# A change to a kernel

A Trainium2 kernel in raw Bass. Each change is traced through the code before it is run; then its result is given, and at the end why.

## The inputs

From the reference program:

~~~python
kernel_name = 'mk_adaln_ffn_d4_seqx_r8_c55d27'
~~~

The reference program's inputs, by name, type and shape:

~~~text
x: float32 [64, 32, 512]
itok_B_3_7: int32 [64]
itok_B_2_6: int32 [64]
itok_Bx16_0_63: int32 [64, 16]
itok_B_207_1644: int32 [64]
itok_B_0_30: int32 [64]
L0_cond_weight: float32 [8, 512, 512]
L0_ffn_gate_w: float32 [512, 8]
L0_ffn_up_w: float32 [512, 1024]
L0_ffn_down_w: float32 [1024, 512]
L0_ffn_fc1_w: float32 [512, 256]
L0_ffn_fc2_w: float32 [256, 512]
L0_ffn_expert_w: float32 [256, 256]
L0_ffn_ln_gamma: float32 [512]
L0_ffn_ln_beta: float32 [512]
L1_cond_W_gate: float32 [1376, 512]
L1_cond_W_up: float32 [1376, 512]
L1_cond_W_down: float32 [512, 1376]
L1_cond_A_gate: float32 [1, 16, 16, 512]
L1_cond_B_gate: float32 [1, 16, 1376, 16]
L1_cond_A_up: float32 [1, 16, 16, 512]
L1_cond_B_up: float32 [1, 16, 1376, 16]
L1_cond_A_down: float32 [1, 16, 16, 1376]
L1_cond_B_down: float32 [1, 16, 512, 16]
L1_ffn_W_base: float32 [512, 512]
L1_ffn_b_base: float32 [512]
L1_ffn_W_gate: float32 [8, 512]
L1_ffn_W_thr: float32 [1, 512]
L1_ffn_b_thr: float32 [1]
L1_ffn_A: float32 [8, 16, 512]
L1_ffn_B: float32 [8, 512, 16]
L2_cond_Wq: float32 [4096, 512]
L2_cond_Wk: float32 [1024, 512]
L2_cond_Wv: float32 [1024, 512]
L2_cond_Wo: float32 [512, 4096]
L2_cond_q_norm_w: float32 [128]
L2_cond_k_norm_w: float32 [128]
L2_cond_k_cache: float32 [64, 32, 8, 128]
L2_cond_v_cache: float32 [64, 32, 8, 128]
L2_ffn_W_base: float32 [512, 512]
L2_ffn_b_base: float32 [512]
L2_ffn_W_router: float32 [8, 512]
L2_ffn_A: float32 [8, 16, 512]
L2_ffn_B: float32 [8, 512, 16]
L3_cond_weights: float32 [32, 32, 32]
L3_ffn_W: float32 [512, 512]
L3_ffn_bias: float32 [512]
L3_ffn_A: float32 [16, 16, 512]
L3_ffn_Bf: float32 [16, 512, 16]
L3_ffn_coeffs: float32 [16]
L3_ffn_scales: float32 [16]
~~~

## The kernel

This version passes the check below. Parts that the changes do not touch are left out, as marked.

~~~python
from contextlib import ExitStack
import itertools
import numpy as np
import concourse.bass as bass
from concourse import mybir
F32 = mybir.dt.float32
F32R = mybir.dt.float32r
I32 = mybir.dt.int32
U32 = mybir.dt.uint32
ALU = mybir.AluOpType
ACT = mybir.ActivationFunctionType
AX = mybir.AxisListType.X
P = 128
NT = 16
NB = 64
D = 512
FT = 11
SCALE = 1.0 / float(np.sqrt(128))
S_ = slice(None)
class Stage:
    def __init__(self, nc, name):
        self.nc, self.name = nc, name
        self.mem, self.marks = ExitStack(), ExitStack()
        self.sems = []
    def sb(self, name, shape, dt=F32):
        return self.mem.enter_context(self.nc.sbuf_tensor(f"{self.name}_{name}", shape, dt))
    def ps(self, name, shape):
        return self.mem.enter_context(self.nc.psum_tensor(f"{self.name}_{name}", shape, F32))
    def pair(self, name, shape):
        return self.sb(name + "H", shape, F32R), self.sb(name + "L", shape, F32R)
    def sem(self, name):
        s = self.marks.enter_context(self.nc.semaphore(f"{self.name}_{name}"))
        self.sems.append(s)
        return s
    def slots(self, name, n, shape, dt=F32, each=1, sems=None, bufs=None):
        return Slots(self, name, n, shape, dt, each, sems, bufs)
    def const(self, name, shape, dt=F32):
        return self.sb(name, shape, dt), self.sem(name)
    def clear(self, sp):
        for s in self.sems:
            sp.sem_clear(s)
class Slots:
    def __init__(self, st, name, n, shape, dt, each, sems, bufs):
        self.n, self.each = n, each
        self.bufs = bufs or [st.sb(f"{name}{i}", shape, dt) for i in range(n)]
        self.sems = sems or [st.sem(f"{name}{i}") for i in range(n)]
    def __getitem__(self, k):
        return self.bufs[k % self.n]
    def sem(self, k):
        return self.sems[k % self.n]
    def at(self, k, part=None):
        return 16 * (self.each * (k // self.n) + (part or self.each))
    def landed(self, k, part=None):
        return self.sem(k), self.at(k, part)
class Chain:
    def __init__(self, sem):
        self.sem, self.n = sem, 0
    def mark(self):
        self.n += 1
        return self.sem, 1
    def last(self):
        return self.sem, self.n
class Weights:
    def __init__(self, st, n, cols, tiles, name="stage", pooled=True, own=0, bufs=None, sems=None):
        self.tiles, self.pooled, self.own = tiles, pooled, own
        self.raw = st.slots(name, n, [P, cols], bufs=bufs, sems=sems)
        self.hi, self.lo_v, self.lo_g = st.sem(name + "_hi"), st.sem(name + "_lov"), st.sem(name + "_log")
# ... lines 68 to 86 left out
    def fetch(self, sp, k):
        if k >= self.raw.n:
            self.ready(sp, k - self.raw.n)
        sp.dma_start(self.view(k), self.tiles[k][2]).then_inc(self.raw.sem(k), 16)
    def high(self, act, k):
        act.wait_ge(self.raw.sem(k), self.raw.at(k))
        act.activation(self.tiles[k][0], self.view(k), ACT.Copy).then_inc(self.hi, 1)
    def low(self, e, k):
        h, l, _ = self.tiles[k]
        e.wait_ge(self.hi, k + 1)
        e.tensor_tensor(l, self.view(k), h.bitcast(F32), ALU.subtract).then_inc(self.lo_g if self.by_pool(k) else self.lo_v, 1)
class Front:
    def __init__(self, st, src, ident, ahead, dst, banks, sems=None, name="front", first=0, bufs=None):
        self.src, self.ident, self.dst, self.first = src, ident, dst, first
        self.nat = st.slots(name + "_nat", ahead, [P, D], sems=sems, bufs=bufs)
        self.ps = [b[:, :].rearrange("p (a n) -> p a n", a=4) for b in banks]
        self.turned, self.hi, self.lo = st.sem(name + "_turned"), st.sem(name + "_hi"), st.sem(name + "_lo")
    def fetch(self, sp, t):
        z = t - self.first
        if z >= self.nat.n:
            sp.wait_ge(self.turned, z - self.nat.n + 1)
        sp.dma_start(self.nat[z][:, :], self.src[t * P:(t + 1) * P, :]).then_inc(self.nat.sem(z), 16)
# ... lines 109 to 121 left out
    def high(self, act, t):
        act.wait_ge(self.turned, t - self.first + 1)
        act.activation(self.dst(t)[0], self.ps[t % 2][:, :, :], ACT.Copy).then_inc(self.hi, 1)
    def low(self, dve, t):
        h, l = self.dst(t)
        dve.wait_ge(self.hi, t - self.first + 1)
        dve.tensor_tensor(l, self.ps[t % 2][:, :, :], h.bitcast(F32), ALU.subtract).then_inc(self.lo, 1)
# ... lines 129 to 136 left out
def keep_busy(pe, out, turn, n):
    for _ in range(n):
        pe.matmul(out, turn, turn, start=True, stop=True)
def low_part(e, pair, src):
    return e.tensor_tensor(pair[1], src, pair[0].bitcast(F32), ALU.subtract)
def fetch_base(sp, S, A, kind, k):
    sp.dma_start(S["quarters"][k].rearrange("p (a n) -> p a n", a=1), rows_of(A[f"base{kind}"], k, 1)).then_inc(S["base_in"][kind][k], 16)
def rows_of(ap, k0, kn):
    return ap.rearrange("(k p) o -> p k o", p=P)[:, k0:k0 + kn, :]
def row_bc(ap, n):
# ... lines 147 to 156 stand in the diff
    y = st.slots("y", 2, None, bufs=S["quarters"][0:2])
    idr, idr_in = st.const("idr", [NB, NB], I32)
    idc, idc_in = st.const("idc", [NB, 1], I32)
# ... lines 160 to 162 left out
    val = st.sb("val", [NB, 8])
# ... lines 164 to 168 left out
    banks = [st.ps(f"ps{i}", [P, D]) for i in range(8)]
    x_in = [st.sem(f"x_in{k}") for k in range(4)]
    w_in = [st.sem(f"w_in{q}") for q in range(16)]
    w_hi, w_lo = st.sem("w_hi"), st.sem("w_lo")
# ... lines 173 to 178 stand in the diff
        return t[:, :, 32 * j:32 * j + 32]
    with nc.Block() as block:
        @block.sync
        def _(sp):
            sp.dma_start(idr[:, :], A["ids0"].rearrange("(a n) -> a n", a=1).broadcast_to([NB, NB])).then_inc(idr_in, 16)
            sp.dma_start(idc[:, :], A["ids0"].rearrange("(n a) -> n a", a=1)).then_inc(idc_in, 16)
            sp.dma_start(iota[:, :], A["iota544"][0:NB, 0:NL]).then_inc(iota_in, 16)
            sp.dma_start(icol[:, :], A["icol"][0:NB, :]).then_inc(icol_in, 16)
# ... lines 187 to 202 stand in the diff
            def high(s):
                if s >= NG:
                    return
                if s >= NX:
                    act.wait_ge(mm, s - NX + 1)
                if s % 2 == 0:
                    act.reg_load(r[0:min(8, NL - 4 * s)], src[0:1, 4 * s:min(4 * s + 8, NL)])
                for j in range(4):
                    v = act.snap(r[4 * (s % 2) + j], min_val=0, max_val=NB - 1)
                    act.activation(lane(xm[s % NX][0], j), xs[:, :, bass.ds(v * 32, 32)], ACT.Copy).then_inc(x_hi, 1)
            def weights(k):
# ... lines 214 to 230 stand in the diff
            steps = Chain(step)
            def low(s):
                if s >= NG:
                    return
                if s % 2 == 0:
                    dve.reg_load(r[0:min(8, NL - 4 * s)], src[0:1, 4 * s:min(4 * s + 8, NL)])
                for j in range(4):
                    v = dve.snap(r[4 * (s % 2) + j], min_val=0, max_val=NB - 1)
                    h, l = (lane(z, j) for z in xm[s % NX])
                    dve.wait_ge(x_hi, 4 * s + j + 1)
                    dve.tensor_tensor(l, xs[:, :, bass.ds(v * 32, 32)], h.bitcast(F32), ALU.subtract).then_inc(x_lo, 1)
            def weights(k):
                for q in range(4 * k, 4 * k + 4):
                    dve.wait_ge(w_hi, q + 1)
                    dve.tensor_tensor(w_tile(W[1], q), w_tile(W[1], q).bitcast(F32), w_tile(W[0], q).bitcast(F32), ALU.subtract).then_inc(w_lo, 1)
            def evict(s):
# ... lines 247 to 249 left out
                dve.tensor_copy(y[s][:, :], banks[s % 8][:, :]).then_inc(copied, 1)
            for z in (idr_in, idc_in, iota_in, icol_in):
                dve.wait_ge(z, 16)
            dve.tensor_copy(row[:, 0:NB], idr[:, :]).then_inc(*steps.mark())
            dve.tensor_copy(val[:, 1:2], idc[:, :]).then_inc(*steps.mark())
            dve.wait_ge(*steps.last())
            dve.scalar_tensor_tensor(row[:, 0:NB], row[:, 0:NB], 64.0, iota[:, 0:NB], ALU.mult, ALU.add).then_inc(*steps.mark())
            dve.scalar_tensor_tensor(val[:, 3:4], val[:, 1:2], 64.0, icol[:, :], ALU.mult, ALU.add).then_inc(*steps.mark())
            dve.wait_ge(*steps.last())
            dve.tensor_scalar(row[:, 0:NB], row[:, 0:NB], val[:, 3:4], None, ALU.is_lt).then_inc(*steps.mark())
# ... lines 260 to 266 stand in the diff
            dve.tensor_scalar(m4[:, :], m4[:, :], val[:, 5:6], None, ALU.mult).then_inc(placed, 1)
            dve.wait_ge(tab_mm, 1)
            dve.tensor_copy(src[:, :], banks[7][0:1, 0:NL]).then_inc(tabled, 1)
# ... lines 270 to 280 stand in the diff
                evict(s)
                low(s + NX)
        @block.tensor
        def _(pe):
# ... lines 285 to 288 left out
            pe.matmul(banks[7][:, 0:NL], icol[:, 0:1].broadcast_to([NB, P]), row[:, :], start=True, stop=True)
            pe.matmul(banks[7][:, P:P + NL], val[:, 1:2].broadcast_to([NB, P]), row[:, :], start=True, stop=True)
            pe.matmul(banks[7][:, 256:256 + NT], m4[:, :], m16[:, :], start=True, stop=True).then_inc(tab_mm, 1)
            pe.wait_ge(tabled, 3)
            def matrices(s0, n):
                pe.reg_load(r[0:n], mat[0:1, s0:s0 + n])
                return [pe.snap(r[m], min_val=0, max_val=7) * D for m in range(n)]
            def group(s, k, passes, first=False, last=False):
                at = own[s % 8] + k * 8 * D
                for m in passes:
                    a, z = xm[s % NX][m == 1], W[m == 2]
                    i = pe.matmul(banks[s % 8][:, :], a[:, k, :], z[:, :, :, :].rearrange("p k a n -> p (k a n)")[:, bass.ds(at, D)],
# ... lines 301 to 313 stand in the diff
                    if k == 3:
                        i.then_inc(mm, 1)
            for s in range(8, NG):
                pe.wait_ge(x_lo, 4 * s + 4)
                pe.wait_ge(copied, s - 7)
                if s % 8 == 0:
                    own = matrices(s, min(8, NG - s))
# ... lines 321 to 324 left out
    S["y0_stores"] = y, NG
    return st
class Lead:
# ... lines 328 to 338 stand in the diff
        self.banks = [mem.enter_context(S["nc"].psum_tensor(f"bank{i}", [P, D], F32)) for i in range(8)]
        flat = self.up[0][:, :, :].rearrange("p a n -> p (a n)")
        self.aw = flat.rearrange("p (a n) -> p a n", a=16)
        rest = self.up[1][:, :, :].rearrange("p a n -> p (a n)")
        self.base = [[tuple(room[:, 512 * (4 * f + 2 * m + z):512 * (4 * f + 2 * m + z) + 512].rearrange("p (k n) -> p k n", k=4)
                            for z in range(2)) for m in range(2)] for room in (rest, self.y0) for f in range(2)]
        self.ast = self.mix[:, 0:2048].rearrange("p (a n) -> p a n", a=16)
        self.nat = [self.mix[:, 2048 + 512 * i:2560 + 512 * i].bitcast(F32) for i in range(2)]
        self.first = [[self.banks[6], self.banks[7]], [self.banks[4], self.banks[5]]]
        self.inner = self.banks[1]
# ... lines 349 to 354 left out
def l0_ffn(nc, A, S, before):
    st = Stage(nc, "l0f")
    ident, ident_in = S["ident"]
    lead = S["lead"]
    up, fc1 = lead.up, lead.fc1
    down = st.pair("down", [P, 8, D])
    ex = [lead.mix[:, 2048 + 512 * z:2560 + 512 * z].rearrange("p (k n) -> p k n", k=2) for z in range(2)]
    fc2 = [lead.mix[:, 1024 * z:1024 * z + 1024].rearrange("p (k n) -> p k n", k=2) for z in range(2)]
    gw = st.sb("gw", [P, 4, 16], F32R)
    rows = st.sb("rows", [P, P])
    yT = [[lead.y0[:, 2048 * z:2048 * z + 2048].rearrange("p (k n) -> p k n", k=4) for z in range(2)], st.pair("yT1", [P, 4, D])]
# ... lines 366 to 370 left out
    bet, bet_in = st.const("bet", [P, D])
    def part(pair, name, k0, kn):
        return *sl(pair, S_, slice(k0, k0 + kn), S_), rows_of(A[name], k0, kn)
# ... lines 374 to 380 stand in the diff
    halves = (slice(0, P), slice(P, 256))
    w2 = Weights(st, 2, D, [(*lead.base[f][m], A[n][f].rearrange("p (k n) -> p k n", k=4))
                            for f in (2, 3, 0, 1) for m, n in enumerate(("wgT", "wuT"))] +
                 [(lead.aw[:, 8 * m:8 * m + 4, h], lead.aw[:, 8 * m + 4:8 * m + 8, h], rows_of(A[n], 0, 4)[:, :, h])
                  for m, n in enumerate(("agT", "auT")) for h in halves], name="stage2", pooled=False, bufs=front.nat.bufs[2:4])
    tokens = Front(st, S["x1"], ident, 2, lambda t: sl(fc1, S_, S_, slice(t * P, (t + 1) * P)), lead.banks[6:8],
                   name="tokens", bufs=front.nat.bufs[0:2])
# ... lines 388 to 395 left out
        st.sem(n) for n in ("fc_mm", "lat_hi", "lat_lo", "gate_mm", "rows_set", "row_copied", "row_turned", "logit", "top", "pair_sum"))
# ... lines 397 to 423 left out
    def bank(cb, i):
        return pw[(22 * cb + i) % 6]
# ... lines 426 to 433 stand in the diff
            sp.dma_start(bet[:, :], row_bc(A["beta"], D)).then_inc(bet_in, 16)
            def x_tile(tt):
# ... lines 436 to 439 left out
            def lead_in(tt):
                if tt == 9:
                    sp.wait_ge(front.turned, NT)
# ... lines 443 to 446 left out
                if tt == 10:
# ... lines 448 to 450 left out
                    sp.reg_load(r8, lead.ids[0:1, 0:8])
# ... lines 452 to 463 left out
            sp.dma_start(lead.ids[:, :], A["ids1"].rearrange("(a n) -> a n", a=1)).then_inc(ids1_in, 16)
            sp.dma_start(lead.bm[:, :], A["bmask"]).then_inc(bm_in, 16)
# ... lines 466 to 481 left out
        def _(pool):
            pool.memset(half[:, 0:1], -0.5).then_inc(half_set, 1)
            pool.memset(rows[:, :], 0.0).then_inc(rows_set, 1)
            for k in range(y_uses - 2, y_uses):
# ... lines 486 to 492 stand in the diff
                w.low(pool, k)
            pool.wait_ge(half_set, 1)
            pool.wait_ge(gam_in, 16)
            pool.wait_ge(bet_in, 16)
            for tt in range(NT):
                if tt in (0, 4):
                    for t in range(8 + tt, 12 + tt):
                        front.gather(pool, t, S["lanes"])
# ... lines 501 to 506 left out
                pool.tensor_tensor(h[:, :], h[:, :], gam[:, :], ALU.mult).then_inc(scaled, 1)
                pool.wait_ge(scaled, tt + 1)
# ... lines 509 to 519 stand in the diff
                    act.wait_ge(up_mm, i + 1)
                    if i >= 2:
                        act.wait_ge(h_lo, i - 1)
# ... lines 523 to 527 left out
                    if cb == 0:
                        for k in extra(m):
                            w.high(act, k)
                        if m >= 6:
                            z = m - 6
                            act.wait_ge(ex_mm, z + 1)
                            act.activation(exf[0][:, z, :], front.ps[z][:, :, :].rearrange("p a n -> p (a n)"), ACT.Copy).then_inc(ex_hi, 1)
# ... lines 535 to 566 left out
        def _(dve):
            def lead_stack():
                dve.wait_ge(ids1_in, 16)
                dve.wait_ge(ex_mm, 2)
                r = [dve.alloc_register(f"dvelead{m}") for m in range(8)]
                dve.reg_load(r, lead.ids[0:1, 0:8])
                w2.ready_to(dve, 11)
# ... lines 574 to 584 stand in the diff
                    dve.wait_ge(relu, i + 1)
                    r = rb[i % 2][:, :]
                    dve.scalar_tensor_tensor(r, bank(cb, m)[:, :], 0.0, r, ALU.max, ALU.mult).then_inc(squared, 1)
                    dve.wait_ge(h_hi, i + 1)
                    low_part(dve, sl(hT, S_, m, S_), r).then_inc(h_lo, 1)
                    if cb == 0:
# ... lines 591 to 593 left out
                        if m >= 6:
                            z = m - 6
                            dve.wait_ge(ex_hi, z + 1)
                            low_part(dve, sl(exf, S_, z, S_), front.ps[z][:, :, :].rearrange("p a n -> p (a n)")).then_inc(ex_lo, 1)
# ... lines 598 to 610 left out
                for t in range(4):
# ... lines 612 to 629 left out
                    dve.scalar_tensor_tensor(h, bank(cb, 12 + 3 * t)[:, :], s[:, 8:9], h, ALU.mult, ALU.add).then_inc(summed, 1)
# ... lines 631 to 637 left out
                    dve.tensor_scalar(h, h, s[:, 16:17], s[:, 19:20], ALU.subtract, ALU.mult).then_inc(normed, 1)
                    if tt == NT - 1:
# ... lines 640 to 642 left out
                        dve.tensor_tensor(h, h, gam[:, :], ALU.mult).then_inc(scaled, 1)
                        dve.wait_ge(scaled, tt + 1)
                        dve.tensor_tensor(h, h, bet[:, :], ALU.add).then_inc(shifted, 1)
                    dve.wait_ge(shifted, tt + 1)
                    dve.wait_ge(*xr.landed(tt, 1))
# ... lines 648 to 654 stand in the diff
                y = yT[cb % 2]
                pe.wait_ge(front.lo, 4 * cb + 4)
                if cb == 0:
                    w.ready_to(pe, 3)
                for m in range(8):
                    bank_free(pe, 22 * cb + m)
                    mm3(pe, bank(cb, m)[:, :], [(sl(up, S_, k, slice(m * P, (m + 1) * P)), sl(y, S_, k, S_)) for k in range(4)]).then_inc(up_mm, 1)
                    if cb == 0 and m == 5:
                        w.ready_to(pe, 5)
                        for z in range(2):
                            out = front.ps[z][:, :, :].rearrange("p a n -> p (a n)")
# ... lines 666 to 686 left out
                pe.transpose(bank(cb, 13)[:, 0:P], rows[:, :], ident[:, :]).then_inc(row_turned, 1)
                for t in range(4):
# ... lines 689 to 694 left out
                    mm3(pe, bank(cb, 11 + 3 * t)[:, :], [(sl(hT, S_, k, c), sl(down, S_, k, S_)) for k in range(8)]).then_inc(down_mm, 1)
# ... lines 696 to 715 left out
def l1_up(nc, A, S, before):
    st = Stage(nc, "l1u")
    ident, _ = S["ident"]
    C, NC = 256, 8
    lead = S["lead"]
# ... lines 721 to 723 left out
    raw = st.slots("raw", 2, None, each=16, sems=S["rows_in"], bufs=[lead.rows, st.sb("rows1", [P, 2, FT * P])])
# ... lines 725 to 729 left out
    pw = lead.banks[0:6]
# ... lines 731 to 737 left out
    front = Front(st, S["x1"], ident, 2, lambda t: sl(xT[t // 2 % 2], S_, S_, slice(t % 2 * P, (t % 2 + 1) * P)),
# ... lines 739 to 741 left out
    steps = [(c, f) for c in range(NC) for f in range(FT)]
# ... lines 743 to 772 left out
    with nc.Block() as block:
# ... lines 774 to 848 left out
        def _(dve):
# ... lines 850 to 859 left out
            def lora(c):
                for m in range(2):
# ... lines 862 to 865 left out
                    dve.tensor_tensor(tmp[m][:, :], bank("t", c, m), bm[:, :], ALU.mult).then_inc(masked, 1)
# ... lines 867 to 877 left out
            for n, (c, f) in enumerate(steps):
# ... lines 879 to 883 left out
                dve.scalar_tensor_tensor(h, h, 1.0, bank("g", c, f), ALU.add, ALU.mult).then_inc(gated, 1)
# ... lines 885 to 888 left out
                dve.scalar_tensor_tensor(ac[n][:, :], h, 0.5, bank("u", c, f), ALU.mult, ALU.mult).then_inc(made, 1)
# ... lines 890 to 895 left out
        def _(pe):
            def lora(c):
                pe.wait_ge(stacked, 8 * c)
                pe.wait_ge(front.lo, 2 * c)
# ... lines 900 to 907 left out
            def low_rank(c, f):
# ... lines 909 to 911 left out
                for m, (kind, mark) in enumerate((("g", gate_mm), ("u", up_mm))):
                    mm3(pe, bank(kind, c, f), [(sl(bs, S_, m, slice(f * P, (f + 1) * P)), sl(tp[c % 2], S_, m, S_))],
                        start=False).then_inc(mark, 1)
# ... lines 915 to 933 left out
def l1_down(nc, A, S, before):
    st = Stage(nc, "l1d")
# ... lines 936 to 943 left out
    pw = [st.ps(f"pw{i}", [P, D]) for i in range(8)]
    tmp = [st.sb(f"tmp{i}", [P, C]) for i in range(2)]
    raw = st.slots("r", 4, None, bufs=S["quarters"][2:4] + [st.sb(f"r{i}", [P, D]) for i in (2, 3)], sems=S["act_in"])
# ... lines 947 to 953 left out
    w = Weights(st, 4, None, [t for z in zip(base_tiles, lora_tiles) for t in z] +
                [(*sl(ahead.gates, S_, slice(k, k + 2), S_), rows_of(A[ahead.src], k, 2)) for k in (0, 2)], pooled=False,
                bufs=S["quarters"][0:2] + [st.sb(f"stage{i}", [P, D]) for i in (2, 3)], sems=S["wd_in"])
# ... lines 957 to 971 left out
    with nc.Block() as block:
        @block.sync
        def _(sp):
            r = [sp.alloc_register(f"spdn{m}") for m in range(8)]
            def fetch_outputs():
                for n in range(4):
                    sp.wait_ge(*o.landed(n))
                for t in range(3):
                    i = 4 * FT + t
                    sp.wait_ge(a_lo, i - 3)
                    sp.dma_start(raw[i][:, :].rearrange("p (k n) -> p k n", k=4),
                                 rows_of(S["d"], 0, 4)[:, :, t * P:(t + 1) * P]).then_inc(raw.sem(i), 16)
            def fetch(cb, ks):
                for k in ks:
                    i = FT * cb + k
                    if k == (0 if cb else 2):
                        for n in range(2 * FT * cb + 18, 2 * FT * cb + 22):
                            sp.wait_ge(*before_a.landed(n))
                    if i >= 4:
                        sp.wait_ge(a_lo, i - 3)
                    sp.dma_start(raw[i][:, :], S["act"][k * P:(k + 1) * P, cb * D:(cb + 1) * D]).then_inc(raw.sem(i), 16)
# ... lines 993 to 1042 left out
            def high(cb, ks):
                for k in ks:
                    i = FT * cb + k
                    act.wait_ge(*raw.landed(i))
                    if i >= NA:
                        u, z = divmod(i - NA, FT)
                        if z == FT - 1:
                            act.wait_ge(t_mm, u + 1)
                        else:
                            act.wait_ge(a_used, (FT - 1) * u + z + 1)
                    act.activation(ap[i % NA][0][:, :], raw[i][:, :], ACT.Copy).then_inc(a_hi, 1)
# ... lines 1054 to 1092 left out
            def low(cb, ks):
                for k in ks:
                    i = FT * cb + k
                    dve.wait_ge(a_hi, i + 1)
                    low_part(dve, sl(ap[i % NA], S_, S_), raw[i][:, :]).then_inc(a_lo, 1)
# ... lines 1098 to 1143 left out
        def _(pe):
# ... lines 1145 to 1152 left out
            def outer(cb):
# ... lines 1154 to 1194 left out
class Rope:
    def __init__(self, st, A, S):
        self.A, self.out = A, S["tabs"]
# ... lines 1198 to 1204 left out
        self.part = st.slots("part", 2, [P, 8, 64], each=1)
    def fetch(self, sp):
        sp.dma_start(self.posi[:, :], self.A["seqcol"]).then_inc(self.posi_in, 16)
        sp.dma_start(self.pcol[:, :], self.A["pcol"]).then_inc(self.pcol_in, 16)
        sp.dma_start(self.invf[:, :], self.A["invf"]).then_inc(self.invf_in, 16)
        for n, (w, w_in) in zip("qk", self.ws):
            sp.dma_start(w[:, :], row_bc(self.A[f"{n}norm"], P)).then_inc(w_in, 16)
# ... lines 1212 to 1240 left out
    def product(self, dve, i):
        table, z, ts = i // 4, i // 2 % 2, slice(8 * (i % 2), 8 * (i % 2) + 8)
        w, w_in = self.ws[table // 2]
# ... lines 1244 to 1265 left out
        self.A, self.x, self.ident = A, S["x2"], S["ident"][0]
# ... lines 1267 to 1269 left out
        self.w, self.w_in = S["wq_raw"], S["wq_in"]
        self.nat = st.slots("x2nat", 2, [P, D])
        self.xT = token_parts(S)
        self.turned, self.hi, self.lo = st.sem("x2_turned"), st.sem("x2_hi"), st.sem("x2_lo")
    def fetch(self, sp):
        for i in (14, 15):
            sp.wait_ge(*self.stores.landed(i))
        for j, t in enumerate(self.tabs):
            for z in range(2):
                sp.dma_start(t[:, z, :, :].rearrange("p t d -> p (t d)"), self.src[j, z]).then_inc(self.come[j], 16)
# ... lines 1280 to 1317 left out
        self.A, self.w = A, w
# ... lines 1319 to 1321 left out
        self.masked, self.hi, self.lo = st.sem("wx_masked"), st.sem("bd_hi"), st.sem("bd_lo")
    def wx(self, m):
        return self.w.raw.bufs[m // 2][:, 512 * (m % 2):512 * (m % 2) + 512].rearrange("p (t j d) -> p t j d", t=4, j=4)
    def fetch(self, sp):
        sp.dma_start(self.jm[:, :], self.A["jmask"]).then_inc(self.jm_in, 16)
# ... lines 1327 to 1334 left out
    def high(self, act, m):
        act.wait_ge(self.masked, 4 * m + 4)
        act.activation(self.bd[0][:, 4 * m:4 * m + 4, :, :], self.wx(m), ACT.Copy).then_inc(self.hi, 1)
    def low(self, dve, m):
        dve.wait_ge(self.hi, m + 1)
        low_part(dve, sl(self.bd, S_, slice(4 * m, 4 * m + 4), S_, S_), self.wx(m)).then_inc(self.lo, 1)
# ... lines 1341 to 1350 left out
        self.A, self.src = A, S["x3"]
# ... lines 1352 to 1361 left out
        self.x_hi, self.x_lo = st.sem("x3_hi"), st.sem("x3_lo")
    def fetch(self, sp):
        A = self.A
        sp.dma_start(self.cf[:, :], A["coef"]).then_inc(self.cf_in, 16)
        sp.dma_start(self.sc[:, :], A["scal"]).then_inc(self.sc_in, 16)
        sp.dma_start(self.araw[:, :, :], rows_of(A["a3n"], 0, 2)).then_inc(self.a_in, 16)
        sp.dma_start(self.braw[:, :, :], rows_of(A["bt3"], 0, 2)).then_inc(self.b_in, 16)
# ... lines 1369 to 1434 left out
def moe(nc, A, S, before, kind, Beside):
    st = Stage(nc, f"moe{kind}")
# ... lines 1437 to 1439 left out
    ident, _ = S["ident"]
# ... lines 1441 to 1461 left out
    w = Weights(st, 5, None, [(*sl(base, S_, slice(k, k + 1), S_), rows_of(A[f"base{kind}"], k, 1)) for k in range(4)] +
                [(*sl(bt, S_, S_, S_), A[f"bt{kind}"].unsqueeze(1))], pooled=False,
                bufs=S["quarters"] + [st.sb("stage4", [P, D])], sems=S["base_in"][kind])
# ... lines 1465 to 1478 left out
            def fetch(tt):
                if tt < NT:
                    if tt == 3 or tt % 4 == 0:
                        for n in range(tt // 4 * 4, tt // 4 * 4 + 4):
                            sp.wait_ge(*before_d.landed(n))
                    if tt >= 9:
                        sp.wait_ge(d_lo, tt - 8)
                    sp.dma_start(dr[tt - 3][:, :, :], rows_of(S["d"], 0, 4)[:, :, tt * P:(tt + 1) * P]).then_inc(dr.sem(tt - 3), 16)
# ... lines 1487 to 1697 left out
def l2_qkv(nc, A, S, before):
    st = Stage(nc, "l2q")
    ident, _ = S["ident"]
# ... lines 1701 to 1704 left out
    w = Weights(st, 3, None, [(*sl(wq[hg % 2], S_, slice(k, k + 1), S_), rows_of(A["wqkv"][hg], k, 1)) for hg in range(8) for k in range(4)],
                own=4, bufs=S["wq_raw"], sems=S["wq_in"])
# ... lines 1707 to 1715 left out
    qs = [st.sb(f"qs{i}", [P, 5, P]) for i in range(2)]
# ... lines 1717 to 1723 left out
    half_set, x_turned, x_hi, x_lo = (st.sem(n) for n in ("half_set", "x_turned", "x_hi", "x_lo"))
# ... lines 1725 to 1729 left out
    steps = [(hg, tt) for hg in range(8) for tt in range(NT)]
# ... lines 1731 to 1747 left out
    with nc.Block() as block:
# ... lines 1749 to 1811 left out
        def _(pool):
# ... lines 1813 to 1818 left out
            lo, hi = slice(0, 64), slice(64, P)
# ... lines 1820 to 1835 left out
            def high(k):
                if k >= 8:
                    act.wait_ge(qkv_mm, NT * (k // 4 - 1))
                w.high(act, k)
# ... lines 1840 to 1956 left out
        def _(pe):
# ... lines 1958 to 1978 left out
            def part(n, ks, cols):
                hg, tt = steps[n]
                return mm3(pe, pa[n % 2][:, cols], [(sl(xT[tt], S_, k, S_), sl(wq[hg % 2], S_, k, cols)) for k in ks],
                           start=ks[0] == 0, stop=ks[-1] == 3)
# ... lines 1983 to 2007 left out
def l2_attn(nc, A, S, before):
    st = Stage(nc, "l2a")
# ... lines 2010 to 2015 left out
    ident, _ = S["ident"]
# ... lines 2017 to 2043 left out
        st.sem(n) for n in ("turned", "new_turned", "t_copied", "new_copied", "pv_mm", "o_copied"))
# ... lines 2045 to 2090 left out
    with nc.Block() as block:
# ... lines 2092 to 2099 left out
            def fetch(g):
                half, b = divmod(g, NB)
                if b % 4 == 0:
                    if g:
                        sp.wait_ge(keyed, g)
                    sp.dma_start(kn0.rearrange("p h z x -> p h (z x)").bitcast(F32), S["kn"][half, b // 4]).then_inc(kr.sem(g // 4), 16)
                if g >= 2:
                    sp.wait_ge(score_mm, 4 * (g - 1))
                sp.dma_start(Qr[g][:, :, :, :].rearrange("p h z x -> p h (z x)").bitcast(F32), S["qT"][half, b]).then_inc(Qr.sem(g), 16)
# ... lines 2109 to 2157 left out
            def low(n):
                pool.wait_ge(chunk_hi, n - 2)
                low_part(pool, chunk_tiles(n), stage[n % 3][0][:, :, :]).then_inc(chunk_g, 1)
# ... lines 2161 to 2188 left out
            def high(n):
                buf, sem = stage[n % 3]
                act.wait_ge(sem, 32 if n == 7 else 16)
                act.wait_ge(pages_v, copied_v(NB - 1))
                act.wait_ge(pages_g, copied_g(NB - 1))
                act.activation(chunk_tiles(n)[0], buf[:, :, :], ACT.Copy).then_inc(chunk_hi, 1)
# ... lines 2195 to 2226 left out
            def low(n):
                dve.wait_ge(chunk_hi, n - 2)
                low_part(dve, chunk_tiles(n), stage[n % 3][0][:, :, :]).then_inc(chunk_v, 1)
# ... lines 2230 to 2299 left out
        def _(pe):
            for i in range(U + LV):
# ... lines 2302 to 2321 left out
                if tr is not None:
# ... lines 2323 to 2331 left out
                    if hg == 0:
                        pe.wait_ge(newed, tr + 4)
                        pe.transpose(ps_x[tr % 2][:, 0:P], pNr[g % 3][:, :], ident[:, :]).then_inc(new_turned, 1)
# ... lines 2335 to 2352 left out
class Parts:
    def __init__(self, S, sems):
        self.ao, self.sems = S["ao"], sems
        self.bufs = [S["nc"].alloc_sbuf_tensor_at(f"part{i}", [P, 4096], F32, offset=S["cache_at"] + 16384 * i)[:, :] for i in range(4)]
# ... lines 2357 to 2361 left out
    def fetch(self, sp, q):
        p, h, n = self.keys[q]
        c = (1, 0, 5, 3, 4, 2, 6)[p]
        sp.dma_start(self.bufs[q % 4].rearrange("p (k x) -> p k x", k=8),
                     self.ao[h, 8 * n:8 * n + 8, :, c].rearrange("k p j x -> p k (j x)")).then_inc(self.sems[q % 4], 16)
    def landed(self, q):
        return self.sems[q % 4], 16 * (q // 4 + 1)
    def tile(self, q, head):
        return self.bufs[q % 4].rearrange("p (b h s) -> p b h s", b=16, h=8)[:, :, head, :]
class Stored:
    def __init__(self, sems):
        self.sems = sems
    def landed(self, i):
        cb, m = divmod(i, 4)
        return self.sems[m // 2][cb // 2], 16
def l2_out(nc, A, S, before):
    st = Stage(nc, "l2o")
    o = [st.sb(f"o{h}", [P, 2, 2, 16, 2, 32]) for h in (1, 0)][::-1]
    ident, _ = S["ident"]
    ahead, parts = S["ahead"], S["parts"]
    st0 = S["stage"][0]
    w = Weights(st, 2, None, [(*ahead.gates, rows_of(A[ahead.src], 0, 4))], pooled=False,
                bufs=[st0[:, 8 * i:8 * i + 8, :].rearrange("p a n -> p (a n)") for i in range(2)])
    blocks = Blocks(st, A, S, w)
    head = nc.alloc_sbuf_tensor_at("wr_head", [P, 3072], F32, offset=S["head_at"])
    early = st0[:, :, :].rearrange("p (k a) n -> p k (a n)", k=8)
# ... lines 2388 to 2397 left out
        st.sem(n) for n in ("x_copied", "y_copied", "x_added", "y_added", "joined", "finished"))
# ... lines 2399 to 2404 left out
    steps = []
# ... lines 2406 to 2439 left out
    def banks(n):
# ... lines 2441 to 2451 left out
    with nc.Block() as block:
        @block.sync
        def _(sp):
# ... lines 2455 to 2482 left out
            for s, (p, k, ns) in enumerate(steps):
# ... lines 2484 to 2507 left out
                if s == N - 12:
# ... lines 2509 to 2513 left out
                    for t in range(3):
                        sp.dma_start(dr[t][:, :].rearrange("p (k n) -> p k n", k=4),
                                     rows_of(S["d"], 0, 4)[:, :, t * P:(t + 1) * P]).then_inc(dr.sem(t), 16)
# ... lines 2517 to 2537 left out
            def high(s):
                if s < N:
                    p, k, ns = steps[s]
                    raw_ready(act, s)
                    if s >= 4:
                        act.wait_ge(out_mm, s - 3)
                    act.activation(wp[s % 4][0][:, :], raw_of(s)[:, 0, :], ACT.Copy).then_inc(w_hi, 1)
                    for z, n in enumerate(ns):
                        t = tile_at[s] + z
                        q = parts.number[p, k // 8, n]
                        act.wait_ge(*parts.landed(q))
                        if t >= 6:
                            act.wait_ge(out_mm, max(i for i in range(N) if tile_at[i] <= t - 6) + 1)
                        act.activation(bp[t % 6][0][:, :].rearrange("p (b s) -> p b s", s=32), parts.tile(q, k % 8), ACT.Copy).then_inc(b_hi, 1)
# ... lines 2552 to 2573 left out
            def low(s):
                if s < N:
                    p, k, ns = steps[s]
                    dve.wait_ge(w_hi, s + 1)
                    low_part(dve, sl(wp[s % 4], S_, S_), raw_of(s)[:, 0, :]).then_inc(w_lo, 1)
                    for z, n in enumerate(ns):
                        t = tile_at[s] + z
                        dve.wait_ge(b_hi, t + 1)
                        low_part(dve, [y[:, :].rearrange("p (b s) -> p b s", s=32) for y in bp[t % 6]],
                                 parts.tile(parts.number[p, k // 8, n], k % 8)).then_inc(b_lo, 1)
# ... lines 2584 to 2655 left out
def l3(nc, A, S, before):
    st = Stage(nc, "l3")
# ... lines 2658 to 2664 left out
    x_hi, x_lo, biased, c_mm, c_half, c_sum, c_hi, c_lo, out_mm, added = (
        st.sem(n) for n in ("x_hi", "x_lo", "biased", "c_mm", "c_half", "c_sum", "c_hi", "c_lo", "out_mm", "added"))
    before_x = S["x3_stores"]
    with nc.Block() as block:
# ... lines 2669 to 2689 left out
        def _(pool):
            pool.wait_ge(bias_in, 16)
            for tt in range(NT):
                if tt >= NF:
                    pool.wait_ge(x_lo, tt - NF + 1)
# ... lines 2695 to 2727 left out
        def _(dve):
            def tokens(tt):
                if tt < NT:
                    dve.wait_ge(x_hi, tt - NF + 1)
                    low_part(dve, sl(xh[tt % 4], S_, S_), xn[tt][:, :]).then_inc(x_lo, 1)
# ... lines 2733 to 2754 left out
        def _(pe):
            def mixed(tt):
                if tt < NT:
                    if tt >= NF:
                        pe.wait_ge(x_lo, tt - NF + 1)
# ... lines 2760 to 2769 left out
    st.mem.close()
    before.marks.close()
    st.marks.close()
# ... lines 2773 to 2779 stand in the diff
    S["kn"] = dram("s_kn", (2, NT, P, 4, 2 * P))
    S["tabs"] = dram("s_tabs", (4, 2, P, 1024))
    S["vn"] = dram("s_vn", (2048, 1024))
    S["wo_sum"] = dram("s_wo_sum", (16, P, 256))
    S["ao"] = dram("s_ao", (2, NB // 4, P, 7, 2, 256))
    S["x4"] = out
    for n in ("x1", "x2", "x3"):
        S[n] = dram("s_" + n, (2048, D))
    outer = ExitStack()
    with outer:
        S["wg"] = (outer.enter_context(nc.sbuf_tensor("wg", [P, NT, 32], F32)), outer.enter_context(nc.semaphore("wgs")))
        S["gather_in"] = [outer.enter_context(nc.semaphore(f"gather_in{i}")) for i in range(4)]
        S["values_in"] = [outer.enter_context(nc.semaphore(f"values_in{i}")) for i in range(2)]
        S["lanes"] = outer.enter_context(nc.sbuf_tensor("lanes", [P, NT], I32))
        S["ident"] = (outer.enter_context(nc.sbuf_tensor("ident", [P, P], F32)), outer.enter_context(nc.semaphore("s_ident")))
        S["stage"] = (outer.enter_context(nc.sbuf_tensor("stage", [P, 16, P], F32)),
                      [outer.enter_context(nc.semaphore(f"s_stage{i}")) for i in range(4)])
        S["quarters"] = [S["stage"][0][:, 4 * i:4 * i + 4, :].rearrange("p a n -> p (a n)") for i in range(4)]
# ... lines 2798 to 2803 stand in the diff
            S["lead"] = Lead(S, early)
            st = l0_ffn(nc, A, S, st)
            st = l1_up(nc, A, S, st)
        stage = ExitStack()
        S["keys"] = stage.enter_context(nc.sbuf_tensor("keys", [P, 17, 2, P], F32R))
        S["ahead"] = Ahead(S["keys"][:, :, :, :].rearrange("p a z n -> p (a z n)"), 1)
        st = l1_down(nc, A, S, st)
        S["cache_at"] = nc.sbuf_base
        S["cache"] = stage.enter_context(nc.sbuf_tensor("cache", [P, NB, 2, P], F32R))
        S["lookup"] = [stage.enter_context(nc.sbuf_tensor(n, shape, dt)) for n, shape, dt in (
            ("seqi", [P, NB], I32), ("seq", [P, NB], F32), ("tabx", [P, NB], I32), ("pr", [P, 2], F32), ("rows", [P, 2, NB], I32))]
        S["head_at"] = nc.sbuf_base
        S["head"] = stage.enter_context(nc.sbuf_tensor("head", [P, 3072], F32R))
        for i, n in enumerate(("q0", "kn0")):
            S[n] = (S["head"][:, 1024 * i:1024 * i + 1024].rearrange("p (h z x) -> p h z x", h=4, z=2),
                    outer.enter_context(nc.semaphore(f"s_{n}")))
        with ExitStack() as mid:
            S["rope"] = [mid.enter_context(nc.sbuf_tensor(n, [P, 2, NT, 64], F32)) for n in ("cosq", "sinq", "cosk", "sink")]
            S["wq_raw"] = [mid.enter_context(nc.sbuf_tensor(f"wqraw{i}", [P, 768], F32)) for i in range(3)]
            S["wq_in"] = [outer.enter_context(nc.semaphore(f"wq_in{i}")) for i in range(3)]
            st = moe(nc, A, S, st, 1, Tables)
            st = l2_qkv(nc, A, S, st)
        S["parts"] = Parts(S, [outer.enter_context(nc.semaphore(f"parts_in{i}")) for i in range(4)])
        st = l2_attn(nc, A, S, st)
        S["ahead"] = Ahead(S["keys"][:, :, :, :].rearrange("p a z n -> p (a z n)"), 2)
        with stage, ExitStack() as mid:
# ... lines 2830 to 2836 left out
            S["xn"] = Slots(None, "xn", 8, None, None, 2, [outer.enter_context(nc.semaphore(f"s_xn{i}")) for i in range(8)],
                            [mid.enter_context(nc.sbuf_tensor(f"xn{i}", [P, D], F32)) for i in range(8)])
# ... lines 2839 to 2908 left out
    A = {n: nc.dram_tensor("in_" + n, a.shape, mybir.dt.from_np(a.dtype), kind="ExternalInput").ap()
         for n, a in arrays.items()}
# ... lines 2911 to 2914 left out
~~~

## The check

Each version is built for the chip and then run in the instruction-level simulator with its race detector on. The run must end, and the outputs must be finite and agree with the reference within bounds. A version can fail by a data race, a semaphore race, a deadlock, NaN or inf, wrong values, a read of memory that it has not written, or a refusal by the build. The simulator fills memory that was never written with NaN and refuses most reads of bytes that still belong to an earlier tile. The race detector takes semaphore waits and drains, with what follows from them, as order. Queue order serves between TensorE's matmuls and transposes, except in the row-tile case below; on another engine it does not order a compute instruction's write after an earlier compute instruction's read, whatever the distance. It also counts as data races, when nothing orders them, two engines on one PSUM bank and 32-partition quadrant, reads included; two matmuls from different row tiles of one tiling mode into one bank and quadrant; and two Pool instructions in which different Q7 cores both read or both write the same 16 partitions, the cores being counted from each operand's start partition. A wait on an engine's compute instruction covers its earlier compute instructions. Most reads of SBUF or PSUM bytes last written under another tensor's name are refused, padding included.

## Change 1, to the kernel above

~~~diff
--- before.py
+++ after.py
@@ -147,10 +147,10 @@
     return ap.rearrange("(a n) -> a n", a=1).broadcast_to([P, n])
 def l0_cond(nc, A, S):
     st = Stage(nc, "l0c")
-    NG = NB // 4 + 7
+    NG = NB // 4 + 6
     NL = 4 * NG
+    xs = st.sb("xs", [P, 4, 2048])
     W = st.pair("w", [P, 4, 8, D])
-    xs = st.sb("xs", [P, 4, 2048])
     NX = 9
     xm = [st.pair(f"xm{i}", [P, 4, P]) for i in range(NX)]
     room = S["stage"][0]
@@ -173,6 +173,7 @@
     step, placed, tab_mm, tabled = (st.sem(n) for n in ("step", "placed", "tab_mm", "tabled"))
     x_hi, x_lo, mm, copied = st.sem("x_hi"), st.sem("x_lo"), st.sem("mm"), st.sem("copied")
     ident, ident_in = S["ident"]
+    early = [S["ring"][:, 1024 * k:1024 * k + 1024] for k in range(3)]
     def w_tile(w, q):
         return w[:, q // 4, 2 * (q % 4):2 * (q % 4) + 2, :]
     def lane(t, j):
@@ -187,16 +188,23 @@
             sp.dma_start(m4[:, :], A["m4"]).then_inc(m4_in, 16)
             sp.dma_start(m16[:, :], A["m16"]).then_inc(m16_in, 16)
             sp.dma_start(pcol[:, :], A["pcol"]).then_inc(pcol_in, 16)
+            sp.dma_start(ident[:, :], A["ident"]).then_inc(ident_in, 16)
+            def matrices(qs):
+                for q in qs:
+                    k, a = q // 4, 2 * (q % 4)
+                    sp.dma_start(w_tile(W[1], q).bitcast(F32),
+                                 A["w0t"][a:a + 2, k * P:(k + 1) * P, :].rearrange("a p n -> p a n")).then_inc(w_in[q], 16)
+            matrices(range(4))
             for k in range(4):
                 sp.dma_start(xs[:, k, :], A["xT"][k * P:(k + 1) * P, :]).then_inc(x_in[k], 16)
-            for q in range(16):
-                k, a = q // 4, 2 * (q % 4)
-                sp.dma_start(w_tile(W[1], q).bitcast(F32),
-                             A["w0t"][a:a + 2, k * P:(k + 1) * P, :].rearrange("a p n -> p a n")).then_inc(w_in[q], 16)
-            sp.dma_start(ident[:, :], A["ident"]).then_inc(ident_in, 16)
+            matrices(range(4, 16))
             for s in range(NG):
                 sp.wait_ge(copied, s + 1)
                 sp.dma_start(S["y0"][s * P:(s + 1) * P, :], y[s][:, :]).then_inc(y.sem(s), 16)
+                if s == NG - 7:
+                    sp.wait_ge(x_lo, 4 * NG)
+                    for k in range(3):
+                        sp.dma_start(early[k].unsqueeze(1), rows_of(A["up"], k, 1)).then_inc(S["up_in"][k], 16)
         @block.scalar
         def _(act):
             r = [act.alloc_register(f"actlane{m}") for m in range(8)]
@@ -214,17 +222,19 @@
                 for q in range(4 * k, 4 * k + 4):
                     act.wait_ge(w_in[q], 16)
                     act.activation(w_tile(W[0], q), w_tile(W[1], q).bitcast(F32), ACT.Copy).then_inc(w_hi, 1)
+            weights(0)
             act.wait_ge(tabled, 1)
             for k in range(4):
                 act.wait_ge(x_in[k], 16)
-            high(0)
-            weights(0)
-            for s in range(1, 8):
+            for s in range(8):
                 high(s)
             for k in range(1, 4):
                 weights(k)
             for s in range(8, NG):
                 high(s)
+            for k in range(3):
+                act.wait_ge(S["up_in"][k], 16)
+                act.activation(S["up_high"][:, k, :], early[k], ACT.Copy).then_inc(S["up_hi"], 1)
         @block.vector
         def _(dve):
             r = [dve.alloc_register(f"dvelane{m}") for m in range(8)]
@@ -260,7 +270,7 @@
             dve.wait_ge(*steps.last())
             dve.reduce_sum(val[:, 4:5], row[:, 0:NB], AX).then_inc(*steps.mark())
             dve.wait_ge(*steps.last())
-            dve.scalar_tensor_tensor(val[:, 5:6], val[:, 1:2], 4.0, val[:, 4:5], ALU.mult, ALU.add).then_inc(*steps.mark())
+            dve.scalar_tensor_tensor(val[:, 5:6], val[:, 1:2], 3.0, val[:, 4:5], ALU.mult, ALU.add).then_inc(*steps.mark())
             dve.wait_ge(*steps.last())
             dve.tensor_scalar(row[:, :], iota[:, :], val[:, 5:6], None, ALU.is_equal).then_inc(placed, 1)
             dve.wait_ge(m4_in, 16)
@@ -270,11 +280,11 @@
             dve.reduce_max(mat[:, 0:NG], banks[7][0:1, P:P + NL].rearrange("p (s j) -> p s j", j=4), AX).then_inc(tabled, 1)
             dve.wait_ge(pcol_in, 16)
             dve.tensor_scalar(lanes[:, :], banks[7][:, 256:256 + NT], 32.0, pcol[:, 0:1], ALU.mult, ALU.add).then_inc(tabled, 1)
+            weights(0)
             dve.wait_ge(tabled, 1)
-            low(0)
-            for s in range(1, 8):
+            for s in range(8):
                 low(s)
-            for k in range(4):
+            for k in range(1, 4):
                 weights(k)
             low(8)
             for s in range(NG):
@@ -301,13 +311,16 @@
                                   start=first and m == passes[0], stop=last and m == passes[-1])
                 return i
             own = matrices(0, 8)
+            pe.wait_ge(ident_in, 16)
+            keep_busy(pe, banks[6][:, 0:P], ident[:, :], 16)
+            pe.wait_ge(x_in[1], 16)
+            keep_busy(pe, banks[6][:, 0:P], ident[:, :], 24)
             for k in range(4):
                 pe.wait_ge(w_hi, 4 * k + 4)
                 for s in range(8):
                     if k == 0:
                         pe.wait_ge(x_lo, 4 * s + 4)
                     group(s, k, (0, 1), first=k == 0)
-            for k in range(4):
                 pe.wait_ge(w_lo, 4 * k + 4)
                 for s in range(8):
                     i = group(s, k, (2,), last=k == 3)
@@ -328,11 +341,13 @@
     def __init__(self, S, mem):
         def tile(name, shape, dt=F32R):
             return mem.enter_context(S["nc"].sbuf_tensor("lead_" + name, shape, dt))
-        self.up = [tile("up" + q, [P, 4, 1024]) for q in "HL"]
+        ring = S["ring"]
+        tile("ring_room", [P, 3072], F32)
+        tile("upH_room", [P, 4, 1024])
+        self.up = [S["up_high"], tile("upL", [P, 4, 1024])]
         self.fc1 = [tile("fc1" + q, [P, 4, 256]) for q in "HL"]
         self.mix = tile("mix", [P, 3072])
         self.y0 = tile("y0", [P, 2 * 4 * D])
-        ring = tile("ring", [P, 3072], F32)
         self.ring = [ring[:, 1024 * i:1024 * i + 1024] for i in range(3)]
         self.rows = ring[:, 0:2 * FT * P].rearrange("p (m n) -> p m n", m=2)
         self.bm, self.ids = tile("bm", [P, 256], F32), tile("ids", [1, NB], I32)
@@ -374,7 +389,8 @@
     w = Weights(st, 3, 1024, [part(up, "up", k, 1) for k in range(4)] +
                 [part(ex, "exT", 0, 2), part(fc2, "fc2", 0, 2), part(fc1, "fc1", 0, 4),
                  (gw[:, :, 0:8], gw[:, :, 8:16], rows_of(A["gw"], 0, 4))] +
-                [part(down, "down", 2 * k, 2) for k in range(4)], bufs=lead.ring)
+                [part(down, "down", 2 * k, 2) for k in range(4)], own=3, bufs=lead.ring, sems=S["up_in"])
+    w.hi = S["up_hi"]
     front = Front(st, S["y0"], ident, 4, lambda t: sl(yT[t // 4 % 2], S_, S_, slice(t % 4 * P, (t % 4 + 1) * P)),
                   lead.banks[6:8], S["gather_in"])
     pw = lead.banks[0:6]
@@ -426,8 +442,6 @@
     with nc.Block() as block:
         @block.sync
         def _(sp):
-            for k in range(3):
-                w.fetch(sp, k)
             w.fetch(sp, 3)
             sp.dma_start(subj[:, :], A["ids3"].rearrange("(a n) -> a n", a=1)).then_inc(subj_in, 16)
             sp.dma_start(gam[:, :], row_bc(A["gamma"], D)).then_inc(gam_in, 16)
@@ -486,7 +500,6 @@
                 pool.wait_ge(*before_y.landed(k))
             for t in range(4):
                 front.gather(pool, t, S["lanes"])
-            w.low(pool, 2)
             for t in range(4, 8):
                 front.gather(pool, t, S["lanes"])
             for k in (5, 8, 11):
@@ -509,11 +522,9 @@
                 pool.tensor_tensor(h[:, :], h[:, :], bet[:, :], ALU.add).then_inc(shifted, 1)
         @block.scalar
         def _(act):
-            for k in range(3):
-                w.high(act, k)
+            w.high(act, 3)
             for t in range(4):
                 front.high(act, t)
-            w.high(act, 3)
             for cb in range(4):
                 for m in range(8):
                     i = 8 * cb + m
@@ -574,11 +585,12 @@
                 for j in range(8):
                     v = dve.snap(r[j], min_val=0, max_val=15)
                     dve.tensor_copy(lead.ast[:, :, 16 * j:16 * j + 16], lead.aw[:, :, bass.ds(v * 16, 16)]).then_inc(stacked, 1)
-            w.low(dve, 0)
-            w.low(dve, 1)
-            for t in range(4):
+            for k in range(3):
+                w.low(dve, k)
+            front.low(dve, 0)
+            w.low(dve, 3)
+            for t in range(1, 4):
                 front.low(dve, t)
-            w.low(dve, 3)
             for cb in range(4):
                 for m in range(8):
                     i = 8 * cb + m
@@ -648,7 +660,7 @@
                     dve.tensor_tensor(x, x, h, ALU.add).then_inc(done, 1)
         @block.tensor
         def _(pe):
-            pe.wait_ge(ident_in, 16)
+            keep_busy(pe, pw[0][:, 0:P], ident[:, :], 20)
             for t in range(4):
                 front.turn(pe, t)
             for cb in range(4):
@@ -2773,7 +2785,7 @@
 def build(nc, A, out):
     def dram(name, shape, dt=F32):
         return nc.dram_tensor(name, shape, dt, kind="Internal").ap()
-    S = {"y0": dram("s_y0", (P * (NB // 4 + 7), D))}
+    S = {"y0": dram("s_y0", (P * (NB // 4 + 6), D))}
     S["act"] = dram("s_act", (FT * P, 2048))
     S["d"] = dram("s_d", (D, 2048))
     S["qT"] = dram("s_qT", (2, NB, P, 4, 2 * P))
@@ -2798,6 +2810,10 @@
         S["wd_in"], S["act_in"] = ([outer.enter_context(nc.semaphore(f"s_{n}{i}")) for i in range(4)] for n in ("wd", "act"))
         S["wo_in"] = outer.enter_context(nc.semaphore("s_wo"))
         S["base_in"] = {kind: [outer.enter_context(nc.semaphore(f"s_base{kind}{i}")) for i in range(5)] for kind in (1, 2)}
+        S["up_in"] = [outer.enter_context(nc.semaphore(f"up_in{i}")) for i in range(3)]
+        S["up_hi"] = outer.enter_context(nc.semaphore("up_hi"))
+        S["ring"] = nc.alloc_sbuf_tensor_at("lead_ring", [P, 3072], F32, offset=nc.sbuf_base)
+        S["up_high"] = nc.alloc_sbuf_tensor_at("lead_upH", [P, 4, 1024], F32R, offset=nc.sbuf_base + 12288)
         st = l0_cond(nc, A, S)
         with ExitStack() as early:
             S["nc"], S["rows_in"] = nc, [outer.enter_context(nc.semaphore(f"rows_in{i}")) for i in range(2)]
~~~

### Trace

1. Hunks in order.
- `NG` goes from 23 to 22, `NL` from 92 to 88; `xs` is allocated before the pair `W`.
- `early[k]`: three 1024-column views of `S["ring"]`.
- SP: `ident` and `w_in[0..3]` loads move ahead of `xs`; at `s == NG - 7` three DMAs of `up` go into `early[k]` on `S["up_in"][k]`.
- ACT: `weights(0)` moves first; new copies `early[k]` to `S["up_high"]` on `S["up_hi"]`.
- DVE: constant 4.0 becomes 3.0; `weights(0)` moves before `low(0..7)`.
- PE: two `keep_busy` runs into `banks[6]`; the two `k` loops merge.
- `Lead`: `ring` and `up[0]` become fixed-address tensors; two room tiles reserve space.
- `l0_ffn`: `own=3`, `sems=S["up_in"]`, `w.hi = S["up_hi"]`; fetches and highs 0..2 removed; `w.low(2)` moves from Pool to DVE; `keep_busy` into `pw[0]` replaces a wait on `ident_in`.
- `build`: smaller `y0`, new semaphores, `lead_ring` and `lead_upH` at `nc.sbuf_base`.

2. Addresses. Let B be `nc.sbuf_base` before `l0_cond`. `lead_ring` is 3072 × 4 = 12288 bytes, at B..B+12288. `lead_upH` is 4096 × 4 = 16384 bytes, at B+12288..B+28672. `xs`, the first allocation of the stage, is 4 × 2048 × 4 = 32768 bytes, at B..B+32768. Both new tensors lie inside `xs`. In `Lead`, `ring_room` and `upH_room` come first with the same sizes, so `upL` starts at B+28672. The `Lead` total is unchanged: the rooms replace `ring` and `upH`.

3. Do the early DMAs overwrite `xs` under a reader? Readers are ACT `high` and DVE `low`. `low` waits `x_hi >= 4s+j+1` and raises `x_lo`. The last one gives `x_lo` = 88 and has waited `x_hi` = 88. SP waits `x_lo, 4 * NG` = 88, which orders the DMAs after both readers. The `xs` loads are covered by ACT's `x_in[k]` waits. The ACT write to `up_high` follows `up_in[k] >= 16`, hence follows the same wait.

4. Can `x_lo` reach 88 while SP stands at s = 15? DVE runs `evict(s); low(s + 9)`, so `low(21)` follows `evict(12)`. `high(21)` waits `mm >= 13`; group 12 waits `x_lo >= 52` and `copied >= 5`. The waits in `evict` are left out; `y` has two slots, and any store wait up to `evict(12)` concerns stores before 12, which SP issued before s = 15. No cycle forms. ACT's tail waits on `up_in` after its last `high`, which it no longer owes to anyone.

5. Names. `early[k]` is written and read under `lead_ring`; `up_high[:, k]` is written by ACT before DVE's `w.low(k)` reads it, for k = 0..2 in `l0_cond` and k = 3 in `l0_ffn`. The room tiles are never accessed. `raw.at(0..2)` = 16 and `raw.at(3)` = 32 on `up_in[0]`, matching one early DMA plus `w.fetch(sp, 3)`. `up_hi` is 3 on entry and `w.high(act, 3)` makes 4, as `low(3)` needs. `by_pool`, `view` and `ready` are left out, so the effect of `own=3` on the `lo_v`/`lo_g` counts cannot be traced.

6. Reordered weights. ACT `weights(0)` waits `w_in[0..3]` only. DVE `weights(0)` waits `w_hi` 1..4, which needs nothing from DVE. It overwrites `W[1]` in place after the ACT read it waited for. In the merged PE loop, k = 0 waits `w_hi` 4, `x_lo` 4..32, `w_lo` 4; k = 3 waits `w_hi` 16 and `w_lo` 16. DVE order is `weights(0)`, `low(0..7)`, `weights(1..3)`, none depending on `mm`. `start` falls on k = 0, pass 0 and `stop` on k = 3, pass 2, each group in its own bank. The sums keep all twelve terms.

7. `keep_busy` in `l0_cond`. It writes `banks[6][:, 0:P]` after `ident_in >= 16`, fp32 operands in SBUF, 128 columns. DVE's table reads are in `banks[7]`, and PE waited `tabled, 3` before. Group 6 follows on the TensorE queue with `start=True` over all 512 columns, overwriting the filler. The Trainium skill, PSUM — Partial Sum Buffer, states that matmuls start and complete in program order. In `l0_ffn` the filler into `pw[0]` is the first PE work of a new block, and `ident_in` was waited on by PE in the earlier block. The start flags inside `mm3` are left out; `up` matmul 0 comes behind the filler in PE order.

8. The constant 3.0. The key is `64·id + index`; `is_lt` and `reduce_sum` give the rank in sorted order, 0..63. The lane is `p = rank + c·id`. `reduce_max` over groups of four lanes picks one matrix per group, with ids 0..7 by `max_val=7`. With c = 3, the last member of id a has `p = r + 3a`, and the first of a larger id b has at least `r + 1 + 3a + 3`, four lanes on. Two lanes four apart never share a group of four. The largest lane is 63 + 21 = 84 < 88, in group 21 < 22. So the lanes fit and no group mixes ids.

9. Empty lanes. Their one-hot column is zero, so `src` = 0 and id = 0; the maximum still returns the group's id, since ids are not negative. `lanes` is `32·p + pcol`, at most 32 × 84 + 31 = 2719, below the 22 × 128 = 2816 rows of `y0`. Stores s = 0..21 write all 2816 rows.

10. Counts that follow `NG`. `reg_load` at s = 20 reads `src[80:88]`, 8 registers, serving s = 20 and 21. `matrices(16, 6)` covers groups 16..21. The tables in `banks[7]` span 0..88, 128..216 and 256..272, disjoint. `S["y0_stores"] = y, NG` passes 22, so Pool waits for uses 20 and 21: slots 0 and 1 at 16 × 11 = 176, eleven stores each. The definition of `y_uses` is left out.

11. Removed blocks in `l0_ffn`. The removed fetches k < 3 carried no wait. The removed highs carried `up_in` waits, now in `l0_cond`. Pool's `w.low(2)` waited `hi >= 3` only; the gathers are preceded by the `before_y` waits, which remain. DVE's lows 0..2 read the ring after `hi >= k+1`; `w.fetch(sp, 3)` refills slot 0 after `ready(sp, 0)`. ACT now does `high(3)` first: it needs fetch 3, which needs DVE low 0, which needs only `up_hi` = 1. DVE `low(3)` needs `high(3)`, which precedes `front.high(0)`. The chain runs forward. `upL` at B+28672 overlays old `xs` and `W` bytes, written only in the later block.

12. Weighing. No printed line yields a fault. The riskiest new access is the DMA into `early[k]` over live `xs` bytes, closed by `sp.wait_ge(x_lo, 4 * NG)`; the lane arithmetic holds with maximum 84 of 88. What remains open is unprinted: the `own=3` counts, the handling of `up_hi` and `up_in` across stages, and `mm3`. The forecast is a pass.

Verdict before the run: it passes the check (chance of passing: 80 in 100).

### Result

The version passed the check. It also gave the right result on a Trainium2 chip.

## Why change 1 passed

A near version read memory that it had not written, or went out of bounds:

~~~text
RuntimeError: Attempt to read data for sbuf tensor lead_ring (id: 40) accessed memory that's potentially conflicting with
  - l0c_xs (line 26, 
~~~

From that version to this one:

~~~diff
--- before.py
+++ after.py
@@ -174,5 +174,5 @@
     x_hi, x_lo, mm, copied = st.sem("x_hi"), st.sem("x_lo"), st.sem("mm"), st.sem("copied")
     ident, ident_in = S["ident"]
-    early = [xs[:, :, :].rearrange("p k n -> p (k n)")[:, 1024 * k:1024 * k + 1024] for k in range(3)]
+    early = [S["ring"][:, 1024 * k:1024 * k + 1024] for k in range(3)]
     def w_tile(w, q):
         return w[:, q // 4, 2 * (q % 4):2 * (q % 4) + 2, :]
@@ -342,5 +342,6 @@
         def tile(name, shape, dt=F32R):
             return mem.enter_context(S["nc"].sbuf_tensor("lead_" + name, shape, dt))
-        ring = tile("ring", [P, 3072], F32)
+        ring = S["ring"]
+        tile("ring_room", [P, 3072], F32)
         tile("upH_room", [P, 4, 1024])
         self.up = [S["up_high"], tile("upL", [P, 4, 1024])]
@@ -2812,4 +2813,5 @@
         S["up_in"] = [outer.enter_context(nc.semaphore(f"up_in{i}")) for i in range(3)]
         S["up_hi"] = outer.enter_context(nc.semaphore("up_hi"))
+        S["ring"] = nc.alloc_sbuf_tensor_at("lead_ring", [P, 3072], F32, offset=nc.sbuf_base)
         S["up_high"] = nc.alloc_sbuf_tensor_at("lead_upH", [P, 4, 1024], F32R, offset=nc.sbuf_base + 12288)
         st = l0_cond(nc, A, S)
~~~

The riskiest access is the early load of `up` into bytes that `xs` occupies. `lead_ring` spans 3072 × 4 = 12288 bytes from `nc.sbuf_base`, inside the 32768 bytes of `xs`. Two things must hold: order and name.

Order comes from `sp.wait_ge(x_lo, 4 * NG)`, which is 88. The last `low` has waited for `x_hi` = 88, so both readers of `xs` are done before the DMAs start.

The name is decided by the check's rule, which fits the conflict that the message reports: most reads of bytes last written under another tensor's name are refused. The near version built `early` from `xs[:, :, :]`, so the DMAs wrote under `l0c_xs`. `Lead` then allocated `lead_ring` over them, and the read of `lead_ring` was refused as conflicting with `l0c_xs`. The message does not name the reader; it is likely `w.low(dve, 0)` through `self.view(k)`.

This version makes `early` a view of `S["ring"]` and sets `ring = S["ring"]` in `Lead`. The DMA, the ACT copy and DVE's `w.low` thus use one tensor, while `ring_room` only reserves the space. In the near version the addresses likely matched too, so the refusal is likely one of naming only; no chip run of that version is shown (not run).

The trace in hindsight. Steps 2, 3 and 5 decided it: the overlay on `xs`, the wait for `x_lo` = 88, and "written and read under `lead_ring`", which is the point the near version failed. Step 11 misnames one wait: the removed highs waited on the stage's own slot semaphores, since `up_in` comes only with this change; the conclusion of the step stands.

Steps 4, 7 and 10 rested partly on left-out lines (the waits in `evict`, `mm3`, `y_uses`), and step 11 on the unprinted `ready`. Step 8 inferred the rank and the lane grouping from partly printed code. The simulator pass and the right result on the chip settle, for these inputs, the open doubts on `own=3`, on `up_hi` and `up_in` across stages, and on `mm3`.

To carry over. When a load for a later stage is moved into an earlier stage's SBUF bytes, check that it waits for the last reader of the old tensor and that it writes through the same tensor name that the later stage reads, since the simulator refuses most reads of bytes last written under another name.
